# A change to a kernel

A Trainium2 kernel in Tile. Each change is traced through the code before it is run; then its result is given, and at the end why.

## The inputs

From the reference program:

~~~python
kernel_name = 'mk_xattn_ffn_d4_seqx_r8_c1eb67'
~~~

The reference program's inputs, by name, type and shape:

~~~text
x: float32 [4, 256, 256]
ctx_2048: float32 [4, 1601, 256]
pos_BxS2: int32 [4, 1601]
itok_BxS_4096_4607: int32 [4, 256]
L0_xattn_W_qkv: float32 [768, 256]
L0_xattn_W_o: float32 [256, 256]
L0_xattn_beta_q: float32 []
L0_xattn_beta_k: float32 []
L0_xattn_gate: float32 []
L0_xattn_log_tau: float32 []
L0_ffn_W1: float32 [8, 256, 512]
L0_ffn_b1: float32 [8, 512]
L0_ffn_W2: float32 [8, 512, 512]
L0_ffn_b2: float32 [8, 512]
L0_ffn_W3: float32 [8, 512, 256]
L0_ffn_b3: float32 [8, 256]
L0_ffn_Wg: float32 [256, 8]
L0_ffn_bg: float32 [8]
L1_xattn_Wq: float32 [2048, 256]
L1_xattn_Wk: float32 [512, 256]
L1_xattn_Wv: float32 [512, 256]
L1_xattn_Wo: float32 [256, 2048]
L1_xattn_q_norm_w: float32 [128]
L1_xattn_k_norm_w: float32 [128]
L1_ffn_weight: float32 [256, 256]
L1_ffn_scale_weight: float32 [256]
L1_ffn_bias: float32 [256]
L2_xattn_q_w: float32 [256, 256]
L2_xattn_q_b: float32 [256]
L2_xattn_k_w: float32 [256, 256]
L2_xattn_k_b: float32 [256]
L2_xattn_v_w: float32 [256, 256]
L2_xattn_v_b: float32 [256]
L2_xattn_k_img_w: float32 [256, 256]
L2_xattn_k_img_b: float32 [256]
L2_xattn_v_img_w: float32 [256, 256]
L2_xattn_v_img_b: float32 [256]
L2_xattn_o_w: float32 [256, 256]
L2_xattn_o_b: float32 [256]
L2_xattn_norm_q_w: float32 [256]
L2_xattn_norm_k_w: float32 [256]
L2_xattn_norm_k_img_w: float32 [256]
L2_ffn_Wg: float32 [256, 8]
L2_ffn_W1: float32 [8, 256, 352]
L2_ffn_W3: float32 [8, 256, 352]
L2_ffn_W2: float32 [8, 352, 256]
L2_ffn_sw1: float32 [256, 352]
L2_ffn_sw3: float32 [256, 352]
L2_ffn_sw2: float32 [352, 256]
L3_xattn_Wq: float32 [256, 2048]
L3_xattn_Wk: float32 [256, 512]
L3_xattn_Wv: float32 [256, 512]
L3_xattn_Wo: float32 [2048, 256]
L3_xattn_q_norm_w: float32 [128]
L3_xattn_k_norm_w: float32 [128]
L3_ffn_w_gate: float32 [256, 8]
L3_ffn_w_gate_up: float32 [8, 256, 256]
L3_ffn_w_down: float32 [8, 128, 256]
L3_ffn_w_sh_gate_up: float32 [256, 1024]
L3_ffn_w_sh_down: float32 [512, 256]
~~~

## The kernel

This version passes the check below. Parts that the changes do not touch are left out, as marked.

~~~python
import math
from contextlib import ExitStack, contextmanager
from itertools import chain
import concourse.bass as bass
import concourse.tile as tile
from concourse import mybir
from concourse._compat import with_exitstack
from concourse.masks import make_identity, make_upper_triangular
F32 = mybir.dt.float32
I32 = mybir.dt.int32
AF = mybir.ActivationFunctionType
ALU = mybir.AluOpType
AX = mybir.AxisListType
P = 128
B = 4
S = 256
D = 256
NC_ = 2
NJ = B * S // P
# ... lines 20 to 22 left out
E = 8
# ... lines 24 to 43 left out
def kernel_body(ctx: ExitStack, tc: tile.TileContext, A, out: bass.AP):
# ... lines 45 to 48 left out
    def ps_tile(shape, tag):
        return pools["ps"].tile(shape, F32, tag=tag, name=tag, bufs=pools[tag])
    def ps_sc():
        return ps_tile([P, 2, 512], "sc")
    def ps_tr():
        return ps_tile([P, 512], "tr")
    def ps_acc():
        return ps_tile([P, 512], "acc")
    def small(shape, tag, bufs=4):
        return sm.tile(shape, F32, tag=tag, name=tag, bufs=bufs)
    @contextmanager
    def rings(n, x=2, **banks):
        pools.update(banks or dict(sc=2, tr=2, acc=2))
        with ExitStack() as st:
            for k, bufs, space in (("w", n, "SB"), ("c", 1, "SB"), ("x", x, "SB"), ("ps", 2, bass.MemoryType.PSUM)):
                if bufs:
                    pools[k] = st.enter_context(
                        tc.tile_pool(name=k + "pool", bufs=bufs, space=getattr(bass.MemoryType, space))
                    )
            yield
# ... lines 69 to 79 left out
    def load_x(j):
        nc.sync.dma_start(X[j], A["x"][j * P : (j + 1) * P, :])
# ... lines 82 to 88 left out
    nc.gpsimd.iota(revi, [[-1, E]], base=E, channel_multiplier=0, allow_small_or_imprecise_dtypes=True)
    cst = pp.tile([P, 72], F32, tag="cst", name="cst")
    nc.sync.dma_start(cst, A["consts"])
# ... lines 92 to 96 left out
    def layernorm(nat=None):
        halves = []
        for hf in range(2):
            xt = pools["x"].tile([P, NC_, 512], F32, tag="xlnT", name="xlnT", bufs=2)
            for pr in range(2):
                ps = ps_tr()
# ... lines 103 to 120 left out
    def load_ctxT(b):
        t = pools["c"].tile([P, NC_, NCTX], F32, tag="ctxT", name="ctxT")
        nc.sync.dma_start(t, A["ctxT"][b])
# ... lines 124 to 129 left out
        ps = ps_acc()
# ... lines 131 to 133 left out
                nc.tensor.matmul(pv[:, j, :], xtok(xT, j, c), wg[:, c, :], start=(c == 0), stop=(c == NC_ - 1))
        lg = pool.tile([P, NJ, E], F32, tag="lg", name="lg")
        if bias is None:
            nc.vector.tensor_copy(lg, pv)
        else:
            nc.vector.tensor_tensor(lg, pv, bias.unsqueeze(1).to_broadcast([P, NJ, E]), ALU.add)
        mx = small([P, NJ], "rt_mx")
        nc.vector.tensor_reduce(mx, lg, AX.X, ALU.max)
        nc.vector.tensor_tensor(lg, lg, bc(mx, E), ALU.subtract)
        nc.scalar.activation(lg, lg, AF.Exp)
        s = small([P, NJ], "rt_s")
        nc.vector.tensor_reduce(s, lg, AX.X, ALU.add)
        nc.vector.reciprocal(s, s)
        pr = pool.tile([P, NJ, E], F32, tag="probs", name="probs")
        nc.vector.tensor_tensor(pr, lg, bc(s, E), ALU.mult)
        return pr
    def first_max(pool, p, tag):
        mx = small([P, NJ], tag + "_m")
        nc.vector.tensor_reduce(mx, p, AX.X, ALU.max)
        oh = pool.tile([P, NJ, E], F32, tag=tag, name=tag)
        nc.vector.tensor_tensor(oh, p, bc(mx, E), ALU.is_equal)
        nc.vector.tensor_tensor(oh, oh, revi.unsqueeze(1).to_broadcast([P, NJ, E]), ALU.mult)
        w = small([P, NJ], tag + "_w")
        nc.vector.tensor_reduce(w, oh, AX.X, ALU.max)
        nc.vector.tensor_tensor(oh, oh, bc(w, E), ALU.is_equal)
        return mx, oh
    def top2(pool, p):
        m1, o1 = first_max(pool, p, "oh1")
        rest = pool.tile([P, NJ, E], F32, tag="rest", name="rest")
        nc.vector.scalar_tensor_tensor(
            rest.rearrange("p j e -> p (j e)"), o1.rearrange("p j e -> p (j e)"), -2.0,
            p.rearrange("p j e -> p (j e)"), ALU.mult, ALU.add,
        )
        m2, o2 = first_max(pool, rest, "oh2")
        nc.vector.tensor_tensor(o1, o1, o2, ALU.add)
# ... lines 169 to 175 stand in the diff
        def load():
            src = A["l3a_wkv"].rearrange("p (c h v o) -> p v c h o", c=NC_, h=KVH, v=2)
            for v in range(2):
                for c in range(NC_):
                    nc.sync.dma_start(wkv[:, v, c].rearrange("p (h o) -> p h o", h=KVH), src[:, v, c])
        def project(b, k, v):
            o, n = CH[k]
            ps = ps_tile([P, 512], "kv")
            for c in range(NC_):
                nc.tensor.matmul(ps[:n], ctxT(b)[:, c, o : o + n], wkv[:, v, c, :], start=(c == 0), stop=(c == NC_ - 1))
            t = pool.tile([P, KVH, HD], F32, tag="kv3", name="kv3", bufs=8)
            nc.scalar.copy(t[:n].rearrange("p h o -> p (h o)"), ps[:n])
            return t
        def keys(b, k):
            n = CH[k][1]
            t = project(b, k, 0)
            sq = pool.tile([P, HD], F32, tag="sq3", name="sq3", bufs=1)
            ss = small([P, KVH], "ss3")
            for h in range(KVH):
                nc.scalar.activation(sq[:n], t[:n, h], AF.Square, scale=HD**-0.5, accum_out=ss[:n, h : h + 1])
            nc.gpsimd.tensor_scalar_add(ss[:n], ss[:n], 1e-6)
            nc.gpsimd.tensor_tensor(ss[:n], ss[:n], mhalf[:n, 0:KVH], ALU.pow)
            nc.gpsimd.tensor_tensor(t[:n], t[:n], ss[:n].unsqueeze(2).to_broadcast([n, KVH, HD]), ALU.mult)
            return t
        def values(b, k):
            n = CH[k][1]
            t = project(b, k, 1)
            nc.sync.dma_start(VD[b][:, 0:n, k, :].rearrange("h p d -> p h d"), t[:n])
# ... lines 204 to 209 stand in the diff
            i = (k - g0) * 32
            if n == P:
                nc.scalar.copy(st[:, :, :, i : i + 32], tr.rearrange("p h (r i) -> p h r i", r=4))
            else:
                for r in range(-(-n // 32)):
                    m = min(32, n - 32 * r)
                    nc.scalar.copy(st[:, :, r, i : i + m], tr[:, :, r * 32 : r * 32 + m])
            if k == g1 - 1:
                for h in range(KVH):
                    nc.sync.dma_start(
                        KD[b][h, :, :, g0 * 32 : g1 * 32], st[:, h, :, 0 : (g1 - g0) * 32]
                    )
        def parts():
            st, before = None, []
            for b in range(B):
                for k in range(EARLY[b]):
                    t = keys(b, k)
                    yield
                    if len(before) == 2:
                        turn(*before.pop(0))
                        yield
                    values(b, k)
                    yield
                    if k in [g[0] for g in GROUPS]:
                        st = pool.tile([P, KVH, 4, 160], F32, tag="kt3", name="kt3", bufs=3)
                        if k == GROUPS[-1][0]:
                            nc.gpsimd.memset(st[:, :, 2:4, 128:160], 0.0)
                    before.append((b, k, t, st))
            for v in before:
                turn(*v)
                yield
        return load, parts()
    def topk_attention(sending, KD, VD):
        ET = mybir.EngineType
        ch = chunks(NCTX)
        full = NCTX // P
        rounds = -(-TOPK0 // 8)
        PIECES = [(0, 512), (512, 512), (1024, 512), (1536, NCTX - 1536)]
        with (
            tc.tile_pool(name="l0a", bufs=2) as pool,
            tc.tile_pool(name="l0a1", bufs=1) as one,
            tc.manual_schedule(engines={ET.PE, ET.Activation, ET.DVE}),
        ):
            w = one.tile([P, 1024], F32, tag="w", name="w")
            nc.sync.dma_start(w, A["l0a_w"])
# ... lines 255 to 257 left out
            nc.sync.dma_start(sc4, A["l0a_s"].partition_broadcast(P))
            state = {}
            def fetch(b):
                t = pool.tile([P, NC_, NCTX], F32, tag="ctxT", name="ctxT", bufs=3)
                for o, n in PIECES if b == 0 else [(0, NCTX)]:
                    nc.sync.dma_start(t[:, :, o : o + n], A["ctxT"][b][:, :, o : o + n])
                if b == 0:
                    load_early()
                cn = pool.tile([P, len(ch), D], F32, tag="cn", name="cn")
                nc.sync.dma_start(
                    cn[:, 0:full, :], A["ctx"][b, 0 : full * P, :].rearrange("(c p) d -> p c d", p=P)
                )
                nc.sync.dma_start(cn[0 : NCTX - full * P, full, :], A["ctx"][b, full * P :, :])
                state[b] = dict(ctxT=t, cn=cn)
            load_early, early = keys_values_early(pool, one, lambda b: state[b]["ctxT"], KD, VD)
            fetch(0)
            for j in range(2, NJ):
                load_x(j)
            fetch(1)
# ... lines 277 to 294 left out
            def normed(b):
# ... lines 296 to 311 left out
                def queries():
                    ps = ps_tr()
# ... lines 314 to 316 left out
                            nc.tensor.transpose(pv[:, c, tt * P : (tt + 1) * P], xl[:, c * P : (c + 1) * P], ident)
                    xT = pool.tile([P, NC_, S], F32, tag="xT", name="xT", bufs=1)
                    nc.scalar.copy(xT, pv)
                    yield
                    ps = ps_acc()
                    pv = ps.rearrange("p (c t) -> p c t", c=NC_)
                    for oc in range(NC_):
                        for ic in range(NC_):
                            nc.tensor.matmul(
                                pv[:, oc, :], wq[:, ic, oc * P : (oc + 1) * P], xT[:, ic, :],
                                start=(ic == 0), stop=(ic == NC_ - 1),
                            )
                    QT = pool.tile([P, NC_, S], F32, tag="QT", name="QT")
                    nc.scalar.activation(QT, pv, AF.Copy, scale=coef)
                    state[b]["QT"] = QT
                    yield
                return stats, scale, queries
            def scores(i):
                b, tt = divmod(i, 2)
                sc = pool.tile([P, NCTX], F32, tag="sc", name="sc", bufs=3)
                for o, n in PIECES:
                    st = ps_tile([P, 512], "s1")
                    for c in range(NC_):
                        nc.tensor.matmul(
                            st[:, :n], state[b]["QT"][:, c, tt * P : (tt + 1) * P],
                            state[b]["ctxT"][:, c, o : o + n], start=(c == 0), stop=(c == NC_ - 1),
                        )
                    nc.scalar.copy(sc[:, o : o + n], st[:, :n])
                    if o + n == NCTX:
                        state["sc", i] = sc
                    yield
            def use(i):
                b, tt = divmod(i, 2)
                pe, cn = state["pe", i], state[b]["cn"]
                PT = pool.tile([P, len(ch), P], F32, tag="PT", name="PT")
# ... lines 352 to 365 stand in the diff
                        nc.tensor.matmul(
                            ps[:, c * P : (c + 1) * P], cn[:n, k, c * P : (c + 1) * P], PT[:n, k, :],
                            start=(k == 0), stop=(k == len(ch) - 1),
                        )
                OT = pool.tile([P, NC_ * P], F32, tag="OT", name="OT")
                nc.scalar.copy(OT, ps[:, 0:S])
                yield
                ps = ps_acc()
                for c in range(NC_):
                    nc.tensor.matmul(
                        ps[:, :D], OT[:, c * P : (c + 1) * P], wo[:, c, :], start=(c == 0), stop=(c == NC_ - 1)
                    )
                state["out", i] = ps
                yield
            def finish(i):
                nc.vector.scalar_tensor_tensor(
                    X[i], state.pop(("out", i))[:, :D], state["s", i], X[i], ALU.mult, ALU.add
                )
            stats, scale, queries = normed(0)
            stats()
            coefficient()
# ... lines 387 to 393 stand in the diff
                while made < upto:
                    next(early)
                    made += 1
            for i in range(NJ):
                b, tt = divmod(i, 2)
                if tt == 0 and b and b + 1 < B:
                    fetch(b + 1)
                if tt == 0 and b + 1 < B:
                    stats, scale, queries = normed(b + 1)
                    stats()
                sc = state["sc", i]
                m8 = small([P, rounds, 8], "m8", 2)
                work = pool.tile([P, NCTX], F32, tag="work", name="work", bufs=1)
                pe = pool.tile([P, NCTX], F32, tag="pe", name="pe")
                state["pe", i] = pe
                src = sc
                todo.get((i, -1), lambda: None)()
                if i in (1, 2):
                    blank(i - 1)
                base, goal = made, goals[i]
                own = iter(())
                if tt == 0 and b + 1 < B:
                    own = queries()
                if i + 1 < NJ:
                    own = chain(own, scores(i + 1))
                for q in range(rounds):
                    nc.vector.max(m8[:, q, :], src)
                    if q < rounds - 1:
                        nc.vector.match_replace(work, m8[:, q, :], src, LOWEST)
                        src = work
                    if q == 4 and i:
                        finish(i - 1)
                    if q:
                        todo.get((i, q), lambda: None)()
                    if q == 0:
                        nm = small([P, 1], "nm")
                        nc.vector.tensor_scalar_mul(nm, m8[:, 0, 0:1], -1.0)
# ... lines 431 to 445 stand in the diff
                nc.vector.scalar_tensor_tensor(pe, sc, thr, pe, ALU.is_ge, ALU.mult, accum_out=s)
                nc.vector.reciprocal(s, s)
                state["s", i] = s
            for _ in use(NJ - 1):
                pass
            finish(NJ - 1)
        r["last"] = batch(B - 1)
        return r
    ROOM = B * S
    ROW = D + 4
    MORE = (2 * ROOM - E) // P
    def sort_constants(pool):
        def table(shape, pattern, base, tag):
            t = pool.tile(shape, F32, tag=tag, name=tag)
            nc.gpsimd.iota(t, pattern, base=base, channel_multiplier=0, allow_small_or_imprecise_dtypes=True)
            return t
        k = dict(
            before=table([P, E], [[ROOM, E]], -1, "k_before"),
            first=table([P, E], [[ROOM, E]], P, "k_first"),
            step=table([P, E - 1], [[P, E - 1]], P, "k_step"),
            expert=table([P, E], [[1, E]], 0, "k_expert"),
            more=table([P, MORE], [[1, MORE]], 0, "k_more"),
            tri8=table([P, E, E], [[1, E], [-1, E]], 0, "k_tri8"),
        )
        nc.vector.tensor_scalar(k["tri8"], k["tri8"], 0.0, 1.0, ALU.is_ge, ALU.mult)
        k["tri"] = pool.tile([P, P], F32, tag="k_tri", name="k_tri")
        make_upper_triangular(nc, k["tri"], val=1.0, diag=True)
        k["ones"] = pool.tile([P, P], F32, tag="k_ones", name="k_ones")
        nc.gpsimd.memset(k["ones"], 1.0)
        return k
    def send_to_experts(pool, k, XS):
        wg = pool.tile([P, NC_, E], F32, tag="wg", name="wg")
        nc.sync.dma_start(wg, A["l0f_wg"])
        bg = pool.tile([P, E], F32, tag="bg", name="bg")
        nc.sync.dma_start(bg, A["l0f_bg"].partition_broadcast(P))
        z = pool.tile([P, ROW], F32, tag="empty", name="empty")
        nc.gpsimd.memset(z, 0.0)
        nc.gpsimd.iota(
            z[:, D : D + 1], [[0, 1]], base=B * S, channel_multiplier=1, allow_small_or_imprecise_dtypes=True
        )
        def blank(h):
            for o in range(h * 4 * ROOM, (h + 1) * 4 * ROOM, ROOM):
                n = ROOM if o + 2 * ROOM <= XS.shape[0] else XS.shape[0] - o
                nc.sync.dma_start(
                    XS[o : o + n, :].rearrange("(r p) d -> p r d", p=P), z.unsqueeze(1).to_broadcast([P, n // P, ROW])
# ... lines 491 to 496 left out
        def batch(b):
# ... lines 498 to 513 left out
            def logits():
                v["nat"] = []
                for i, j in enumerate(js):
                    mv, rstd = v["st"][i]
                    xl = pool.tile([P, ROW], F32, tag="nat", name="nat", bufs=4)
                    nc.vector.tensor_scalar(xl[:, 0:D], X[j], mv[:, 0:1], rstd, ALU.subtract, ALU.mult)
                    nc.gpsimd.iota(
                        xl[:, D : D + 1], [[0, 1]], base=j * P, channel_multiplier=1,
# ... lines 522 to 524 left out
                ps = ps_tr()
# ... lines 526 to 555 left out
            def ranks():
# ... lines 557 to 565 left out
                _, o2 = best(rest, m2, "r_o2")
# ... lines 567 to 582 left out
                )
                nx = small([P, E], "r_next", 2)
                nc.vector.tensor_tensor(nx, cum[:, 1, :], both[:, 1, :], ALU.add)
                r["cum"] = nx
                nc.vector.tensor_tensor(r["comb"][:, 2 * b : 2 * b + 2, :], both, p, ALU.mult)
                nc.vector.tensor_tensor(m1, m1, m2, ALU.subtract)
                for i, xl in enumerate(v["nat"]):
                    for q, val in enumerate((w1, m2, m1)):
                        nc.gpsimd.tensor_copy(xl[:, D + 1 + q : D + 2 + q], val[:, i : i + 1])
                v["o"] = (o1, o2)
            def send():
                at = t3("r_at")
                nc.vector.tensor_tensor(at, v["rk"], k["before"].unsqueeze(1).to_broadcast([P, 2, E]), ALU.add)
                f = small([P, 2, 2], "r_f", 2)
                for c, oh in enumerate(v["o"]):
                    nc.vector.tensor_tensor(oh, oh, at, ALU.mult)
                    nc.vector.tensor_reduce(f[:, c, :], oh, AX.X, ALU.add)
                nc.vector.tensor_copy(r["row"][:, b], f)
                for c in range(2):
                    for i in range(2):
                        ins = nc.gpsimd.indirect_dma_start(
                            XS[:, :], bass.IndirectOffsetOnAxis(ap=r["row"][:, b, c, i : i + 1], axis=0),
                            v["nat"][i], None,
                        ).ins
                        tc.declare_no_dep(ins, group="rows", reason="no two tokens have the same row of an expert")
                        tc.add_to_no_dep_group("rows", ins)
            return stats, logits, exps, ranks, send
        return r, batch, blank
    def sparse_moe(r, k, XS, XD, tabs):
        ET = mybir.EngineType
        NT = E + MORE
        with (
            tc.tile_pool(name="l0w", bufs=1) as wpool,
            tc.tile_pool(name="l0f", bufs=2) as pool,
            tc.tile_pool(name="l0f1", bufs=1) as one,
# ... lines 618 to 629 stand in the diff
            ps = ps_acc()
            nc.tensor.matmul(ps[:, 0:E], k["ones"], r["cum"], start=True, stop=True)
            cnt = small([P, E], "d_cnt", 1)
            nc.vector.tensor_copy(cnt, ps[:, 0:E])
            over = small([P, E, E - 1], "d_over", 1)
            nc.vector.tensor_tensor(
                over, cnt.unsqueeze(2).to_broadcast([P, E, E - 1]),
                k["step"].unsqueeze(1).to_broadcast([P, E, E - 1]), ALU.is_gt,
            )
            nc.vector.tensor_reduce(cnt, over, AX.X, ALU.add)
            upto = small([P, E], "d_upto", 1)
            t8 = small([P, E, E], "d_t8", 1)
            nc.vector.tensor_tensor(t8, k["tri8"], cnt.unsqueeze(1).to_broadcast([P, E, E]), ALU.mult)
            nc.vector.tensor_reduce(upto, t8, AX.X, ALU.add)
            oh = one.tile([P, MORE, E], F32, tag="d_oh", name="d_oh")
            g = one.tile([P, MORE, E], F32, tag="d_g", name="d_g")
            wide = [P, MORE, E]
            more = k["more"].unsqueeze(2).to_broadcast(wide)
            nc.vector.tensor_tensor(oh, more, upto.unsqueeze(1).to_broadcast(wide), ALU.is_ge)
            ex = small([P, MORE], "d_ex", 1)
            nc.vector.tensor_reduce(ex, oh, AX.X, ALU.add)
            nc.vector.tensor_tensor(
                oh, k["expert"].unsqueeze(1).to_broadcast(wide), ex.unsqueeze(2).to_broadcast(wide), ALU.is_equal
            )
            nc.vector.tensor_tensor(cnt, cnt, upto, ALU.subtract)
            nc.vector.scalar_tensor_tensor(cnt, cnt, float(P), k["first"], ALU.mult, ALU.add)
            nc.vector.scalar_tensor_tensor(
                g, more, float(P), cnt.unsqueeze(1).to_broadcast(wide), ALU.mult, ALU.add
            )
            nc.vector.tensor_tensor(g, g, oh, ALU.mult)
            row = small([P, MORE], "d_row", 1)
            nc.vector.tensor_reduce(row, g, AX.X, ALU.add)
            none = small([P, MORE], "d_none", 1)
            nc.vector.tensor_scalar(none, ex, E - 0.5, float(E * ROOM), ALU.is_gt, ALU.mult)
            nc.vector.tensor_tensor(row, row, none, ALU.add)
            nc.vector.tensor_scalar(ex, ex, E - 1.0, 4096.0, ALU.min, ALU.mult)
            ix = one.tile([P, 2, MORE], I32, tag="d_ix", name="d_ix")
            nc.vector.tensor_copy(ix[:, 0, :], row)
            nc.vector.tensor_copy(ix[:, 1, :], ex)
            def registers(engine, which, top):
                return nc.values_load_multi_w_load_instructions(
# ... lines 671 to 676 stand in the diff
            bias = one.tile([P, 2, MORE, 4], F32, tag="d_b", name="d_b")
            for layer in range(2):
                t4 = pool.tile([P, 1024], F32, tag="wd1024", name="d_t4", bufs=1)[:, 0 : MORE * 4 * E]
                t4 = t4.rearrange("p (d c e) -> p d c e", d=MORE, c=4)
                nc.vector.tensor_tensor(
                    t4, oh.unsqueeze(2).to_broadcast([P, MORE, 4, E]),
                    b12[:, layer].rearrange("p e c -> p c e").unsqueeze(1).to_broadcast([P, MORE, 4, E]), ALU.mult,
                )
                nc.vector.tensor_reduce(bias[:, layer], t4, AX.X, ALU.add)
            for h in range(2):
                cT = one.tile([E, 4 * P], F32, tag="cT", name="cT")
                tr = ps_tr()
                for q in range(4):
                    nc.tensor.transpose(tr[0:E, q * P : (q + 1) * P], r["comb"][:, h * 4 + q, :], ident)
                nc.scalar.copy(cT, tr[0:E, :])
                for q in range(4):
                    ps = ps_acc()
                    nc.tensor.matmul(ps[:, 0:D], cT[:, q * P : (q + 1) * P], b3, start=True, stop=True)
# ... lines 695 to 709 stand in the diff
                    nc.tensor.transpose(tr[:, c * P : (c + 1) * P], tiles[t]["x"][:, c * P : (c + 1) * P], ident)
                xT = pool.tile([P, NC_, P], F32, tag="xsT", name="xsT")
                nc.vector.tensor_copy(xT, tr[:, 0:D].rearrange("p (c t) -> p c t", c=NC_))
                tiles[t]["h"] = xT
            def weights(t, n):
                o, size = ((0, 1024), (1024, 2048))[n]
                if t < E:
                    w = W[:, t * 4096 + o : t * 4096 + o + size]
                else:
                    w = pool.tile([P, size], F32, tag=f"wd{size}", name=f"wd{size}", bufs=n + 1)
                    nc.vector.tensor_copy(w, W[:, bass.ds(at_dve[t - E] + o, size)])
                tiles[t]["w", n] = w.rearrange("p (c h) -> p c h", h=512)
            def layer(t, n):
                v = tiles[t]
                h, wt = v["h"], v["w", n]
                kc = wt.shape[1]
                ps = ps_acc()
                for hc in range(4):
                    for q in range(kc):
                        nc.tensor.matmul(
                            ps[:, hc * P : (hc + 1) * P], wt[:, q, hc * P : (hc + 1) * P], h[:, q, :],
                            start=(q == 0), stop=(q == kc - 1),
                        )
                nx = pool.tile([P, 4, P], F32, tag=f"h{n}", name=f"h{n}")
                for hc in range(4):
                    b = b12[:, n, t, hc : hc + 1] if t < E else bias[:, n, t - E, hc : hc + 1]
                    nc.scalar.activation(nx[:, hc, :], ps[:, hc * P : (hc + 1) * P], AF.Gelu, bias=b)
                v["h"] = nx
            def last(t):
                v = tiles[t]
                ps = ps_acc()
                for q in range(4):
                    if t < E:
                        o = t * 4096 + 3072 + q * D
                        w3 = W[:, o : o + D]
                    else:
                        w3 = W[:, bass.ds(at_pe[t - E] + (3072 + q * D), D)]
                    nc.tensor.matmul(ps[:, 0:D], v["h"][:, q, :], w3, start=(q == 0), stop=(q == 3))
                y = pool.tile([P, D], F32, tag="y", name="y", bufs=3)
                nc.vector.tensor_scalar(y, ps[:, 0:D], v["g"], 1.0, ALU.mult, ALU.mult)
                nc.gpsimd.indirect_dma_start(
                    XD[:, :], bass.IndirectOffsetOnAxis(ap=v["to"], axis=0), y, None, compute_op=ALU.add
                )
            def weigh(t):
                v = tiles[t]
                x = v["x"]
                v["to"] = small([P, 1], "y_to", 4).bitcast(I32)
                nc.vector.tensor_copy(v["to"], x[:, D : D + 1])
                g = small([P, 1], "y_g")
                w1 = float(E - t) if t < E else first[:, t - E : t - E + 1]
# ... lines 760 to 767 stand in the diff
                if t + 4 < NT:
                    fetch(t + 4)
                if t + 1 < NT:
                    turn(t + 1)
                if t < NT:
                    layer(t, 0)
                if t >= 2:
                    last(t - 2)
                if t < NT:
                    weigh(t)
                    weights(t, 1)
                if t + 1 < NT:
                    weights(t + 1, 0)
                if 1 <= t <= NT:
                    layer(t - 1, 1)
                if t >= 1:
                    next(angles, None)
            for _ in angles:
                pass
            for j in range(NJ):
                nc.sync.dma_start(X[j], XD[j * P : (j + 1) * P, :])
    def rope_tables(pool, tabs):
        nch = tabs[0].shape[1] - S // P
        nw = pool.tile([P, 2, HD], F32, tag="rt_nw", name="rt_nw", bufs=1)
        nc.sync.dma_start(nw, A["l1a_nw"].partition_broadcast(P))
        nc.vector.tensor_scalar_mul(nw[:, 0, :], nw[:, 0, :], HD**-0.5)
        def angle(b, c0, m, pf):
            r = pool.tile([P, m * 64], F32, tag="ang_r", name="ang_r", bufs=2)
            q = pool.tile([P, m * 64], F32, tag="ang_q", name="ang_q", bufs=2)
            nc.vector.tensor_tensor(
                r.rearrange("p (c f) -> p c f", c=m),
                pf[:, c0 : c0 + m].unsqueeze(2).to_broadcast([P, m, 64]),
                invf.unsqueeze(1).to_broadcast([P, m, 64]), ALU.mult,
            )
# ... lines 802 to 810 left out
        def products(b, c0, m, r, q):
            sin, cos = (v.rearrange("p (c f) -> p c f", c=m) for v in (r, q))
            for w, m, at in ((nw[:, 1, :], m, c0), (nw[:, 0, :], S // P, nch)):
                if at == nch and c0:
# ... lines 815 to 826 left out
        for b in range(B):
            pi = pool.tile([P, nch], I32, tag="pos_i", name="pos_i", bufs=2)
            nc.sync.dma_start(pi, A["pos"][b])
            pf = pool.tile([P, nch], F32, tag="pos_f", name="pos_f", bufs=2)
            yield
            nc.vector.tensor_copy(pf, pi)
            for c0 in range(0, nch, 3):
                m = min(3, nch - c0)
                waiting.append((b, c0, m, *angle(b, c0, m, pf)))
                yield
# ... lines 837 to 841 left out
    def gqa(xT, key, tabs=None, early=None):
# ... lines 843 to 846 left out
        W = nch * 32
        lens = [sum(max(0, min(32, n - 32 * r)) for _, n in ch) for r in range(4)]
# ... lines 849 to 852 left out
        with (
            tc.tile_pool(name=key, bufs=2) as pool,
            tc.tile_pool(name=key + "1", bufs=1) as one,
            tc.manual_schedule(engines={ET.PE, ET.Activation, ET.DVE, ET.Pool}),
        ):
            if not rope:
                nw = one.tile([P, 2, HD], F32, tag="nw", name="nw")
                nc.sync.dma_start(nw, A[key + "_nw"].partition_broadcast(P))
# ... lines 861 to 864 left out
            for i in range(3):
                t = ps_tile([P, 512], f"sc{i}")
                nc.vector.memset(t[64:P, lens[3] : W], LOWEST)
# ... lines 868 to 873 left out
            def weights(u):
# ... lines 875 to 879 left out
                for t, n in ((wkv, "_wkv"), (wq, "_wq")):
                    nc.sync.dma_start(t, A[key + n].rearrange("p (c h o) -> p c h o", c=NC_, h=KVH)[:, :, kv, :])
                nc.sync.dma_start(wo, A[key + "_wo"].rearrange("p (k h o) -> p k h o", k=KVH, h=GRP)[:, kv])
# ... lines 883 to 885 left out
            def keys_values(u):
                st = state[u]
                if "KT" not in st:
                    st["KT"] = pool.tile([P, 4, W], F32, tag="KT", name="KT")
                    st["V"] = pool.tile([P, nch, HD], F32, tag="V", name="V", bufs=3)
                return st["KT"], st["V"]
            def load_keys(u, t):
# ... lines 893 to 895 left out
                def load():
                    KT, V = keys_values(u)
                    KD, VD = (d[b][kv] for d in early[1:])
                    nc.sync.dma_start(KT[:, :, 0 : n * 32], KD[:, :, 0 : n * 32])
                    nc.sync.dma_start(V[:, 0:whole], VD[:, 0:whole])
                    if n > whole:
                        nc.sync.dma_start(V[0 : NCTX - whole * P, whole], VD[0 : NCTX - whole * P, whole])
                at(t, "early", load)
            def produce_keys(u, g, t):
                b = u // KVH
                pair = pairs[g]
                c0, n, m = 2 * g, pair[0][1], len(pair)
# ... lines 908 to 911 left out
                def fetch():
                    if c0 >= lead:
                        v["x"] = pool.tile([P, NC_, 2 * P], F32, tag="cx", name="cx", bufs=4)
                        nc.sync.dma_start(v["x"][:, :, 0 : m * n], A["ctxT"][b, :, :, o : o + m * n])
                    if rope:
                        v["tab"] = pool.tile([P, 2, 2, HD], F32, tag="tab", name="tab", bufs=4)
                        nc.sync.dma_start(v["tab"][:, 0:m], tabs[b][:, c0 : c0 + m])
                def project():
                    st = state[u]
                    keys_values(u)
                    v["ps"] = ps_tr().rearrange("p (i o) -> p i o", i=2)
                    for i in range(m):
                        for c in range(NC_):
                            lhs = v["x"][:, c, i * P : i * P + n] if c0 >= lead else xtok(xT, b * 2 + c0 + i, c)
# ... lines 926 to 928 left out
                def norm():
# ... lines 930 to 935 left out
                    evac(state[u]["V"][:n, c0 : c0 + m, :], v["ps"][:n, :m, HD:])
# ... lines 937 to 944 left out
                def transpose():
                    v["tr"] = ps_tr()
                    for i in range(m):
                        nc.tensor.transpose(v["tr"][:, i * P : i * P + n], v["k"][:n, i, :], ident[:n, :n])
                def out():
                    KT, tr = state[u]["KT"], v["tr"]
                    if n == P:
                        evac(
                            KT[:, :, c0 * 32 : (c0 + m) * 32].rearrange("p r (k i) -> p k r i", k=m),
                            tr[:, 0 : m * P].rearrange("p (k r i) -> p k r i", k=m, r=4),
                        )
                    else:
                        for r in range(-(-n // 32)):
                            k = min(32, n - 32 * r)
                            evac(KT[:, r, c0 * 32 : c0 * 32 + k], tr[:, r * 32 : r * 32 + k])
                at(t - 3, "early", fetch)
# ... lines 961 to 976 left out
            def produce_queries(u, tt, t):
                b = u // KVH
                v = {}
                def fetch():
                    if rope:
                        v["tab"] = pool.tile([P, 2, HD], F32, tag="tabq", name="tabq")
                        nc.sync.dma_start(v["tab"], tabs[b][:, nch + tt])
                def project():
                    if tt == 0:
                        state[u]["QT"] = pool.tile([P, 2, GRP * P], F32, tag="QT", name="QT")
                    v["ps"] = ps_tr()
# ... lines 988 to 1013 left out
                def transpose():
                    v["tr"] = ps_tr()
# ... lines 1016 to 1019 left out
                at(t - 3, "early", fetch)
                begin(t, project, norm, scale, rotate, transpose, out)
            def scores(i, q):
# ... lines 1023 to 1027 left out
                if q % 2 == 0:
                    pes.append(pool.tile([P, 4, W], F32, tag="pe", name="pe", bufs=4))
                pe = pes[q // 2]
                made = []
                for a in range(2):
# ... lines 1033 to 1041 left out
                    made.append((sc[:, 0:W], pe[:, k, :], ms[:, 0, g * 4 + k : g * 4 + k + 1], ms[:, 1, g * 4 + k : g * 4 + k + 1]))
                def rest():
                    for sc, w, top, s in made:
# ... lines 1045 to 1047 left out
            def combine(i):
# ... lines 1049 to 1051 left out
                def turn():
                    tr = ps_tr()
# ... lines 1054 to 1068 left out
                def back():
                    v["tr"] = ps_tr()
# ... lines 1071 to 1093 left out
            def values(i):
# ... lines 1095 to 1112 left out
                def project():
                    v["ps"] = ps_tr()
# ... lines 1115 to 1127 left out
            for u in range(units):
                made = -(-loaded(u) // 2)
                n = len(pairs) - made + 2
                t0 = 16 * (u - 1) - 4 if u else -13
                if made:
# ... lines 1133 to 1135 left out
                for g in range(n):
# ... lines 1137 to 1139 left out
                    else:
                        produce_keys(u, made + g - 2, t)
# ... lines 1142 to 1155 left out
    def linear(xT):
        with tc.tile_pool(name="l1f", bufs=1) as one:
            w = wslot()
            nc.sync.dma_start(w[:, 0:512], A["l1f_w"])
            wt = w[:, 0:512].rearrange("p (c o) -> p c o", c=NC_)
            sb = one.tile([P, 2, D], F32, tag="sb", name="sb")
            nc.sync.dma_start(sb, A["l1f_sb"].partition_broadcast(P))
# ... lines 1163 to 1170 left out
    def image_text(xT):
# ... lines 1172 to 1182 left out
        with (
            tc.tile_pool(name="l2a", bufs=2) as pool,
            tc.tile_pool(name="l2a1", bufs=1) as one,
            tc.manual_schedule(engines={ET.PE, ET.Activation, ET.DVE, ET.Pool}),
        ):
            w = one.tile([P, 3072], F32, tag="w", name="w")
            nc.sync.dma_start(w, A["l2a_w"])
# ... lines 1190 to 1194 left out
            for kind, lo, hi in ((0, 0, P), (1, 0, half), (1, half, P), (2, 0, P)):
                nc.sync.dma_start(
                    kvp[lo:hi, kind, :], A["l2a_kvp"][1 if kind == 2 or lo else 0].partition_broadcast(hi - lo)
                )
            qp = one.tile([P, 3, D], F32, tag="qp", name="qp")
            nc.sync.dma_start(qp, A["l2a_qp"].partition_broadcast(P))
# ... lines 1201 to 1233 left out
            def fetch(b):
                state[b] = dict(
                    ctxT=load_ctxT(b),
                    KT=pool.tile([P, G4, NCTX], F32, tag="KT", name="KT"),
                    QT=pool.tile([P, G4, S], F32, tag="QT0", name="QT0"),
                )
            def produce_queries(b, tt, t, bank):
# ... lines 1241 to 1257 left out
                def transpose():
                    v["tr"] = ps_tr().rearrange("p (g t) -> p g t", g=G4)
# ... lines 1260 to 1272 left out
            def produce_keys(b, k, t, bank):
# ... lines 1274 to 1285 left out
                def norm():
# ... lines 1287 to 1289 left out
                    for lo, hi, place in [[(0, n, k)], [(0, half, k), (half, n, nch)], [(0, n, k)]][kind]:
                        vk = vbufs[b % 2][lo:hi, place, 0 : NH2 * VW].rearrange("p (h d) -> p h d", h=NH2)
# ... lines 1292 to 1298 left out
                def transpose():
                    v["tr"] = ps_tr().rearrange("p (g t) -> p g t", g=G4)
# ... lines 1301 to 1331 left out
            def queries(i, t):
                b, g = groups[i]
                v = {}
                def transpose():
                    v["tr"] = ps_tr()
# ... lines 1337 to 1346 left out
            def weights(i, k):
# ... lines 1348 to 1353 left out
                for q, (o, _) in enumerate(pair):
# ... lines 1355 to 1363 left out
            def values(i, c):
# ... lines 1365 to 1368 left out
                for q, (o, n) in enumerate(pairs[c]):
                    k = 2 * c + q
                    kind = (k >= mixed) + (k > mixed)
                    for a, place in [[(0, k)], [(0, k), (1, nch)], [(1, k)]][kind]:
                        for j in range(4):
                            h = g * 4 + j
                            nc.tensor.matmul(
                                acc[32 * j : 32 * j + 32, a, :], V[:n, place, h * VW : h * VW + 32], pt[:n, j, q, :],
                                start=(k == 0), stop=(k == nch - 1), skip_group_check=True,
                            )
            def finish(i, t):
# ... lines 1380 to 1384 left out
                def transpose():
                    v["tr"] = ps_tr()
# ... lines 1387 to 1409 left out
                def turn():
                    v["tr"] = ps_tr()
# ... lines 1412 to 1421 left out
                def project():
                    v["ps"] = ps_tr()
# ... lines 1424 to 1440 left out
            for b in range(B):
                t0 = LEN * G4 * (b - 1) if b else first
                at(t0 - 2 if b else t0, "early", lambda b=b: fetch(b))
                for k in range(nch + 2):
                    t = t0 + (k // 5 * LEN + SLOTS[k % 5] if b else k)
                    bank = (lambda: ps_sc()[:, 0, :]) if b == 0 else ps_tr
# ... lines 1447 to 1478 left out
    def capacity_moe(xT, nat):
        with (
            tc.tile_pool(name="l2f", bufs=2) as pool,
            tc.tile_pool(name="l2f1", bufs=1) as one,
        ):
            wg = one.tile([P, NC_, E], F32, tag="wg", name="wg")
            nc.sync.dma_start(wg, A["l2f_wg"])
            shw = wslot()
            nc.sync.dma_start(shw[:, 0:2176], A["l2f_sw"])
# ... lines 1488 to 1498 left out
            nc.gpsimd.iota(slot, [[1, CAP]], base=0, channel_multiplier=0, allow_small_or_imprecise_dtypes=True)
# ... lines 1500 to 1506 left out
            place = one.tile([P, NJ, E], F32, tag="place", name="place")
            nc.vector.tensor_tensor(place, pv, oh, ALU.mult)
            nc.vector.tensor_scalar_add(place, place, -1.0)
            seat = one.tile([P, NJ, E, CAP], F32, tag="seat", name="seat")
            for j in range(NJ):
                nc.vector.tensor_tensor(
                    seat[:, j], slot.unsqueeze(1).to_broadcast([P, E, CAP]),
                    place[:, j, :].unsqueeze(2).to_broadcast([P, E, CAP]), ALU.is_equal,
# ... lines 1515 to 1527 left out
            for e in range(E):
                w = wslot()
                nc.sync.dma_start(w[:, 0:2176], A["l2f_w"][e])
# ... lines 1531 to 1544 left out
                ps = ps_tr()
# ... lines 1546 to 1548 left out
            s1, s3, s2 = views(shw)
            for hf in range(2):
                hS = pool.tile([P, 3, 512], F32, tag="hS", name="hS")
                for hc, (o, n) in enumerate(H2C):
                    pg, pu = ps_acc(), ps_acc()
                    for ps, wt in ((pg, s1), (pu, s3)):
# ... lines 1555 to 1559 left out
                for t in range(4):
                    ps = ps_tr()
# ... lines 1562 to 1566 left out
            for j in range(NJ):
                sT = pool.tile([P, E, P], F32, tag="sT", name="sT")
                for k in range(2):
                    tr = ps_tr()
# ... lines 1571 to 1577 left out
    def shared_moe(xT):
        with (
            tc.tile_pool(name="l3f", bufs=2) as pool,
            tc.tile_pool(name="l3f1", bufs=1) as one,
        ):
            wg = one.tile([P, NC_, E], F32, tag="wg", name="wg")
            nc.sync.dma_start(wg, A["l3f_wg"])
            ws = []
            for k in range(2):
                w = wslot()
                nc.sync.dma_start(w[:, 0:3072].rearrange("p (e f) -> p e f", e=4), A["l3f_w"][:, k * 4 : (k + 1) * 4, :])
                ws += [w[:, i * 768 : (i + 1) * 768] for i in range(4)]
            shw = wslot()
            nc.sync.dma_start(shw[:, 0:3072], A["l3f_sw"])
# ... lines 1592 to 1606 left out
            for gus, downs, e in parts:
                for hf in range(2):
# ... lines 1609 to 1615 left out
                    for t in range(4):
                        j = hf * 4 + t
                        ps = ps_tr()
# ... lines 1619 to 1630 left out
    dp = ctx.enter_context(tc.tile_pool(name="dram", bufs=1, space=bass.MemoryType.DRAM))
    tabs = [dp.tile([P, nch1, 2, HD], F32, tag=f"rope{b}", name=f"rope{b}") for b in range(B)]
    KD, VD = [], []
    for b in range(B):
        KD.append(dp.tile([KVH, P, 4, len(CH) * 32], F32, tag=f"keys{b}", name=f"keys{b}"))
        VD.append(dp.tile([KVH, P, len(CH), HD], F32, tag=f"values{b}", name=f"values{b}"))
    XS = dp.tile([E * ROOM + P, ROW], F32, tag="xs", name="xs")
    XD = dp.tile([ROOM + P, D], F32, tag="xd", name="xd")
    with tc.tile_pool(name="sort", bufs=1) as sortp:
        k = sort_constants(sortp)
        with rings(0, x=0, s1=2, kv=2, tr=2, acc=2):
            r = topk_attention(lambda: send_to_experts(sortp, k, XS), KD, VD)
        with rings(0, x=0, tr=3, acc=5):
            sparse_moe(r, k, XS, XD, tabs)
# ... lines 1645 to 1654 left out
    with rings(0, sc0=1, sc1=1, sc2=1, tr=4, acc=1):
        gqa(layernorm(), "l3a", early=(EARLY, KD, VD))
# ... lines 1657 to 1664 left out
def _layout(np, a):
# ... lines 1666 to 1681 left out
    r["l0a_w"] = cat([_fold(np, g("W_qkv")[:D].T), _fold(np, g("W_o").T)], 1)
# ... lines 1683 to 1688 left out
    r["l0f_w"] = np.stack([cat([_fold(np, g(k)[e]) for k in ("W1", "W2", "W3")], 1) for e in range(E)])
    for key, name in (("l1a", "L1_xattn_"), ("l3a", "L3_xattn_")):
        g = lambda k: a[name + k]
        wq, wk, wv, wo = (g(k).T if key == "l1a" else g(k) for k in ("Wq", "Wk", "Wv", "Wo"))
# ... lines 1693 to 1697 left out
    r["l1f_w"] = _fold(np, a["L1_ffn_weight"].T)
    r["l1f_sb"] = np.stack([a["L1_ffn_scale_weight"], a["L1_ffn_bias"]])
    g = lambda k: a["L2_xattn_" + k]
    both = lambda p: cat([g(p[0]).T, g(p[1]).T], 1)
    r["l2a_w"] = cat(
        [_fold(np, both(("k_w", "v_w"))), _fold(np, both(("k_img_w", "v_img_w"))),
         _fold(np, g("q_w").T), _fold(np, g("o_w").T)], 1,
# ... lines 1705 to 1733 left out
~~~

## The check

Each version is built for the chip and then run in the instruction-level simulator with its race detector on. The run must end, and the outputs must be finite and agree with the reference within bounds. A version can fail by a data race, a semaphore race, a deadlock, NaN or inf, wrong values, a read of memory that it has not written, or a refusal by the build. The simulator fills memory that was never written with NaN and refuses most reads of bytes that still belong to an earlier tile. Tile gives a tile its slot at its first write; tiles of one tag take their slots in the order in which the code first writes them, while other ready work may be reordered; a deadlock over slots is found when the kernel is built. The race detector takes semaphore waits and drains, with what follows from them, as order. Queue order serves between TensorE's matmuls and transposes, except in the row-tile case below; on another engine it does not order a compute instruction's write after an earlier compute instruction's read, whatever the distance. It also counts as data races, when nothing orders them, two engines on one PSUM bank and 32-partition quadrant, reads included; two matmuls from different row tiles of one tiling mode into one bank and quadrant; and two Pool instructions in which different Q7 cores both read or both write the same 16 partitions, the cores being counted from each operand's start partition. A wait on an engine's compute instruction covers its earlier compute instructions. Most reads of SBUF or PSUM bytes last written under another tensor's name are refused, padding included.

## Change 1, to the kernel above

~~~diff
--- before.py
+++ after.py
@@ -169,7 +169,7 @@
         nc.vector.tensor_tensor(o1, o1, p, ALU.mult)
         return m1, m2, o1
     CH = chunks(NCTX)
-    EARLY = [len(CH), len(CH), 4, 0]
+    EARLY = [len(CH), 12, 0, 0]
     def keys_values_early(pool, one, ctxT, KD, VD):
         GROUPS = [(0, 4), (4, 8), (8, len(CH))]
         wkv = one.tile([P, 2, NC_, KVH * HD], F32, tag="wkv3", name="wkv3")
@@ -204,6 +204,7 @@
         def turn(b, k, t, st):
             n = CH[k][1]
             g0, g1 = next(g for g in GROUPS if k < g[1])
+            g1 = min(g1, EARLY[b])
             tr = ps_tr().rearrange("p (h k) -> p h k", h=KVH)
             for h in range(KVH):
                 nc.tensor.transpose(tr[:, h, :n], t[:n, h], ident[:n, :n])
@@ -352,14 +353,13 @@
                 groups = range(0, len(ch), 4)
                 for c0 in groups:
                     group = ch[c0 : c0 + 4]
-                    ps = ps_tr()
+                    ps = ps_tr() if c0 % 8 else ps_tile([P, 512], "s1")
                     pv = ps.rearrange("p (c t) -> p c t", c=4)
                     for m, (o, n) in enumerate(group):
                         nc.tensor.transpose(pv[:n, m, :], pe[:, o : o + n], ident)
                     n = group[0][1]
                     nc.scalar.copy(PT[:n, c0 : c0 + len(group), :], pv[:n, 0 : len(group), :])
-                    if c0:
-                        yield
+                yield
                 ps = ps_acc()
                 for c in range(NC_):
                     for k, (o, n) in enumerate(ch):
@@ -387,7 +387,7 @@
             scale()
             for _ in chain(queries(), scores(0)):
                 pass
-            goals = [18, 29, 37, 48, 56, 67, 75, 3 * sum(EARLY)]
+            goals = [13, 23, 31, 41, 49, 59, 66, 3 * sum(EARLY)]
             made = 0
             def fill(upto):
                 nonlocal made
@@ -431,15 +431,14 @@
                         if tt == 0 and b + 1 < B:
                             scale()
                         for m, _ in enumerate(use(i - 1) if i else ()):
-                            if m in (0, 1, 3):
-                                fill(made + 1)
+                            fill(min(goal, made + (2, 1, 0)[m]))
                         base = made
                     else:
                         if q == 2:
                             nc.scalar.activation(pe, sc, AF.Exp, bias=nm)
-                        next(own, None)
-                        next(own, None)
-                        fill(base + (goal - base) * q // (rounds - 1))
+                        for m in (2 * q - 1, 2 * q):
+                            next(own, None)
+                            fill(base + (goal - base) * m // (2 * rounds - 2))
                 last = TOPK0 - 1
                 thr = m8[:, last // 8, last % 8 : last % 8 + 1]
                 s = small([P, 1], "s0")
@@ -618,12 +617,14 @@
             tc.manual_schedule(engines={ET.PE, ET.Activation, ET.DVE}),
         ):
             W = wpool.tile([P, E * 4096], F32, tag="w", name="w")
-            for e in range(E):
-                nc.sync.dma_start(W[:, e * 4096 : (e + 1) * 4096], A["l0f_w"][e])
             b12 = one.tile([P, 2, E, 4], F32, tag="b12", name="b12")
             nc.sync.dma_start(b12, A["l0f_b12"])
             b3 = one.tile([E, D], F32, tag="b3", name="b3")
             nc.sync.dma_start(b3, A["l0f_b3"])
+            def load(experts):
+                for e in experts:
+                    nc.sync.dma_start(W[:, e * 4096 : (e + 1) * 4096], A["l0f_w"][e])
+            load(range(3))
             angles = rope_tables(one, tabs)
             for f in r["last"]:
                 f()
@@ -671,6 +672,16 @@
                     ix[0:1, which, :], engines=[engine], min_val=0, max_val=top,
                     skip_runtime_bounds_check_because="made from counts of tokens that add up to twice their number",
                 )[1]
+            tiles = [{} for _ in range(NT)]
+            def place(t, T):
+                return T[t * ROOM : t * ROOM + P, :] if t < E else T[bass.ds(rows[t - E], P), :]
+            def fetch(t):
+                x = pool.tile([P, ROW], F32, tag="xs", name="xs", bufs=5)
+                nc.sync.dma_start(x, place(t, XS))
+                tiles[t]["x"] = x
+            for t in range(4):
+                fetch(t)
+            load(range(3, E))
             rows = registers(ET.SP, 0, E * ROOM)
             at_pe = registers(ET.PE, 1, (E - 1) * 4096)
             at_dve = registers(ET.DVE, 1, (E - 1) * 4096)
@@ -695,15 +706,8 @@
                     j = h * 4 + q
                     residual(j, ps[:, 0:D])
                     nc.sync.dma_start(XD[j * P : (j + 1) * P, :], X[j])
-            tiles = [{} for _ in range(NT)]
-            def place(t, T):
-                return T[t * ROOM : t * ROOM + P, :] if t < E else T[bass.ds(rows[t - E], P), :]
             first = one.tile([P, MORE], F32, tag="d_first", name="d_first")
             nc.vector.tensor_scalar(first, ex, -1.0 / 4096.0, float(E), ALU.mult, ALU.add)
-            def fetch(t):
-                x = pool.tile([P, ROW], F32, tag="xs", name="xs", bufs=5)
-                (nc.scalar if t < 4 else nc.sync).dma_start(x, place(t, XS))
-                tiles[t]["x"] = x
             def turn(t):
                 tr = ps_tr()
                 for c in range(NC_):
@@ -760,8 +764,6 @@
                 nc.vector.tensor_scalar(g, x[:, D + 1 : D + 2], w1, x[:, D + 3 : D + 4], ALU.is_equal, ALU.mult)
                 nc.vector.tensor_tensor(g, g, x[:, D + 2 : D + 3], ALU.add)
                 v["g"] = g
-            for t in range(4):
-                fetch(t)
             turn(0)
             weights(0, 0)
             for t in range(NT + 2):
~~~

### Trace

1. Hunks in order.
 - `EARLY` goes from `[len(CH), len(CH), 4, 0]` to `[len(CH), 12, 0, 0]`; it touches KD, VD, kt3, kv3 and what `gqa` loads.
 - `turn` clips `g1` with `min(g1, EARLY[b])`.
 - `use` takes tag `s1` for c0 = 0 and 8, `tr` for the others, and yields once after all transposes.
 - `goals` gets new numbers.
 - The fill calls around `use(i - 1)` and in the later rounds are respaced.
 - W loads are split: experts 0 to 2, then the rest.
 - `tiles`, `place`, `fetch` and four fetches move before `registers`, and all four move from the scalar queue to sync.
 - The old definitions and old fetch loop go.

2. Size of CH. `PIECES` ends with `NCTX - 1536`, kt3 has 160 = 5 * 32 columns, and the last group is (8, len(CH)). The memset covers columns 128:160, so the fifth chunk of that group is the partial one and len(CH) = 13. The old total 3 * (13 + 13 + 4) = 90 follows its goal 75 sensibly.

3. Does `next(early)` run dry? Items are 13 + 12 = 25. The first two items yield twice, since `before` holds fewer than 2 entries; the other 23 yield three times; the tail yields twice: 4 + 69 + 2 = 75. `3 * sum(EARLY)` = 75. The 75th `next` lands on the last yield, so no StopIteration arises and the final turn is emitted.

4. Does every KD block of b = 1 get stored? k = 3: g1 = 4, columns 0:128. k = 7: g1 = 8, columns 128:256. k = 11: group (8, 13), g1 = min(13, 12) = 12, `k == g1 - 1` holds, and KD columns 256:384 take `st[:, h, :, 0:128]`. Chunks 8 to 11 have n = P, so i = 0, 32, 64, 96 fill all four r blocks: every byte read is written. The memset at 128:160 for b = 1 is unused. For b = 0, min(13, 13) = 13 and nothing changes. For b = 2 and 3 the inner loop is empty.

5. What does `gqa` read for b = 1? `KT[:, :, 0 : n * 32]` with n = 12 reads 384 columns, exactly those stored. V reads 0:whole; lines 893-895 are left out, but the guard `if n > whole` and the tail's source rows show that whole stops at the full chunks, here 12. Then VD places 0 to 11 are read, each written by `values`. The partial chunk must come from `produce_keys`: made = 6, pairs = 7, n = 7 - 6 + 2 = 3, so g = 2 gives `produce_keys(u, 6, t)`, c0 = 12. That takes the `n != P` branch and writes KT columns from 384, disjoint from the load. `keys_values` returns one KT and V for both paths, so no second tile appears.

6. For b = 2, loaded goes 4 to 0: made = 0, n = 9, pairs 0 to 6. This is the shape b = 3 already has, and `if made:` skips the load, so the never-written KD[2] and VD[2] are not read. The KT pad for the partial chunk stays in the state b = 2 and 3 left it in. The exact slot times for n = 3 are in left-out lines and cannot be checked.

7. Is ctxT alive when the early work reads it? Three slots. b = 0's items end at step 3 * 13 - 2 = 37; step 38 begins b = 1. `fetch(3)`, the fourth tile, is issued at i = 4, and made after i = 3 is goals[3] = 41. So all projections on ctxT(0) precede it in code; scores of b = 0 ended too. ctxT(1) was fetched up front and its slot is never reused. No slot cycle.

8. `use`: groups are c0 = 0, 4, 8, 12. `c0 % 8` is 0, 4, 0, 4: s1, tr, s1, tr. `rings(0, x=0, s1=2, kv=2, tr=2, acc=2)` names s1, so `pools["s1"]` exists and eight banks remain. Each group's scalar copy follows its transposes in code, so with PE and Activation in code order two tiles per tag suffice; scores' s1 tiles are likewise copied out before their yield. Shape [P, 512] splits as c = 4, t = 128. For c0 = 12 one transpose writes `pv[:n, 0, :]` and the copy reads the same n rows.

9. Yields of `use` are now 3: after transposes, after OT, after out. `(2, 1, 0)[m]` covers m = 0, 1, 2. The old version did one step at m = 0, 1 (both before the PV matmuls) and one at 3 (after OT): 2 before, 1 after, the same as now. Could that hold up cn(2)? `fetch(2)`'s cn waits on use(1)'s PV at i = 2; between sit two early steps, the same number, with kv3 at 8 slots spanning four items. The older items' `values` DMAs precede `fetch(2)` in code, so the slots they hold are released without cn(2).

10. Rounds: for q = 1 to rounds - 1 there are still two `next(own, None)` each, so scores(i + 1) is complete as before. The last m = 2 * rounds - 2 gives exactly goal. Trip i = 0: base 0, goal 13. i = 3: up to 41. i = 7: 66 to 75; `use(6)` adds at most 3, capped by `min(goal, ...)`. acc: PV's tile is freed by the OT copy, out's is held to `finish(i - 1)` at q == 4, in unchanged order.

11. sparse_moe names. `fetch(t)` for t < 4 takes the static branch because E = 8, so `rows`, bound later, is not evaluated. From t = 8 on it is evaluated in the main loop, after `registers`. xs has 5 slots: four early fetches plus fetch(4) at t = 0 fit; fetch(5) at t = 1 follows turn(0) and weigh(0), the readers of tile 0.

12. Is XS complete when read? The fetches come after `for f in r["last"]: f()`, which issues the final batch's scatters. "declare_no_dep" with group "rows" names the scatters only; the fetch is not in the group, so its read of XS still depends on the writes through Tile's tracking, which gives a semaphore wait. The Trainium skill's DMA page says a DMA that reads another's output needs the completion semaphore, not the same queue; the tracked dependency provides it whichever queue issues.

13. SP order in the code: load(0..2), four fetches waiting on scatters, load(3..7), registers. Could the scatters need something later on SP? They need DVE ranks, rows and `nat`; none comes from W or ix. b12 and b3 are issued before. The weights for t = 3 are first read at t = 2's `weights(3, 0)`, after load in code, and the dynamic W reads follow too. W's parts do not overlap, so the split adds no hazard. Removing DMA issues from the Activation queue removes no wait that compute relied on: `turn` reads the tile under its own dependency.

14. Space: no tile grows; kt3, kv3, xs and W keep their sizes.

15. Weighing. No fault shows in the printed lines. The riskiest new access is `gqa`'s read of KD[1] columns 256:384, closed by `g1 = min(g1, EARLY[b])`, which makes the k = 11 store fire. Next is the earlier XS fetch on sync, closed by its position after `r["last"]`. The residual doubt is the hidden timing for n = 3. The forecast is a pass.

Verdict before the run: it passes the check (chance of passing: 84 in 100).

### Result

The version passed the check. It also gave the right result on a Trainium2 chip.

## Why change 1 passed

A near version produced NaN or inf:

~~~text
NonfiniteError: keys1_90 has 65536 nan elements, 33.33333333333333%
~~~

From that version to this one:

~~~diff
--- before.py
+++ after.py
@@ -205,4 +205,5 @@
             n = CH[k][1]
             g0, g1 = next(g for g in GROUPS if k < g[1])
+            g1 = min(g1, EARLY[b])
             tr = ps_tr().rearrange("p (h k) -> p h k", h=KVH)
             for h in range(KVH):
~~~

The likeliest break is the cut `EARLY[1] = 12` inside the group `(8, len(CH))`. `turn` stores keys only when `k == g1 - 1`. `len(CH)` is 13, so the group's unclipped end would ask for k = 12, which batch 1 no longer makes early. `g1 = min(g1, EARLY[b])` makes it 12, so k = 11 fires the store to `KD[1]` columns 256:384 from `st[:, h, :, 0:128]`, all written by chunks 8 to 11.

The near version lacks only that line. Its message names `keys1_90`, with 65536 NaN elements, a third. That fits the read `KD[:, :, 0 : n * 32]` of one head with n = 12: 128 * 4 * 384 = 196608 elements, of which the unstored 128 columns are 128 * 4 * 128 = 65536. The rule comes from the code and the check: DRAM never written holds NaN. In the kernel before the change, `[len(CH), len(CH), 4, 0]` ended every batch on a group edge, so no clip was needed.

The moved `XS` fetches stay behind the last scatters in code, outside the group "rows", so Tile still orders them.

The trace in hindsight. The forecast was right. Step 4 decided it, with step 5 matching the stored columns to those read. Step 13 is false in "first read at t = 2's `weights(3, 0)`": for `t < E` that call only slices `W`, and the first read is the matmul in `layer(3, 0)` at t = 3. The load still precedes it. Steps 5 and 6 rested partly on left-out lines around `loaded` and `load_keys`; the near message supports n = 12, and the pass settles the doubt about slot timing for n = 3.

To carry over. When a producer's count is cut so that it ends inside a group whose store fires on the group's last index, check that the trigger index is still reached and that the stored columns equal those the consumer loads.
